# A change to a kernel

A Trainium2 kernel in raw Bass. Each change is traced through the code before it is run; then its result is given, and at the end why.

## The inputs

From the reference program:

~~~python
kernel_name = 'mk_sandwich_d1_jaxref_r8_c51f67'
~~~

The reference program's inputs, by name, type and shape:

~~~text
L0_attn_hidden_states: float32 [1, 1024, 256]
L0_attn_q_a_w: float32 [192, 256]
L0_attn_q_a_ln_w: float32 [192]
L0_attn_q_b_w: float32 [3072, 192]
L0_attn_kv_a_w: float32 [1088, 256]
L0_attn_kv_a_ln_w: float32 [64]
L0_attn_kv_b_w: float32 [4096, 64]
L0_attn_o_w: float32 [256, 2048]
L0_attn_sp_q_w: float32 [256, 256]
L0_attn_sp_k_w: float32 [256, 256]
L0_attn_sp_v_w: float32 [256, 256]
L0_attn_sp_o_w: float32 [256, 256]
L0_attn_gate_w: float32 [2, 256]
L0_attn_gate_b: float32 [2]
L0_ffn_up_kernel: float32 [256, 1024]
L0_ffn_up_bias: float32 [1024]
L0_ffn_down_kernel: float32 [1024, 256]
L0_ffn_down_bias: float32 [256]
~~~

## The kernel

This version passes the check below. Parts that the changes do not touch are left out, as marked.

~~~python
from contextlib import ExitStack
import numpy as np
import concourse.bass as bass
from concourse import mybir
F32 = mybir.dt.float32
F32R = mybir.dt.float32r
I32 = mybir.dt.int32
ALU = mybir.AluOpType
ACT = mybir.ActivationFunctionType
AX = mybir.AxisListType.X
P = 128
S, HID = 1024, 256
H, NOPE, ROPE, DV = 16, 128, 64, 128
DQ = NOPE + ROPE
QR, LAT = 192, 64
# ... lines 16 to 18 left out
NK = HID // P
NP = H // 2
HALF = 512
# ... lines 22 to 25 left out
def prologue(nc, a, d, g, sem):
    jobs = [("w1T", k) for k in range(NK)] + [("xT", k, 0) for k in range(NK)] + [("spT", 0)]
# ... lines 28 to 32 left out
    index = {j: n for n, j in enumerate(jobs)}
# ... lines 34 to 36 left out
    by_act = [j in act_jobs for j in jobs]
    with ExitStack() as ctx:
        def sb(name, shape, dt=F32):
            return ctx.enter_context(nc.sbuf_tensor(name, shape, dt))
        bank = [ctx.enter_context(nc.psum_tensor(f"a_bank{i}", [P, HALF], F32)) for i in range(8)]
# ... lines 42 to 67 left out
        ident, cpair, gates, xT, wst = g["ident"], g["cpair"], g["gates"], g["ctx67"], g["wst"]
# ... lines 69 to 77 left out
        ev_act = sem("ev_act")
        ev_dve = sem("ev_dve")
# ... lines 80 to 95 left out
        def evacuated(eng, n):
            for s, flag in ((ev_act, True), (ev_dve, False)):
                count = sum(b == flag for b in by_act[:n + 1])
                if count:
                    eng.wait_ge(s, count)
# ... lines 101 to 111 left out
        def sync_program(sp):
# ... lines 113 to 124 left out
            for h in range(2):
                rows = heads[NOPE:DQ].rearrange("d (n two) r -> d n two r", two=2)[:, :, h, :]
                at = slice(64 * h, 64 * h + 64)
                sp.dma_start(wpe[at, :, 0:QR], rows).then_inc(s_wpe, 16)
                sp.dma_start(wpe[at, :, QR:256], rows[:, :, P:QR]).then_inc(s_wpe, 16)
            sp.dma_start(lnq[:, :], a["q_a_ln_w"].rearrange("(a n) -> a n", a=1).broadcast_to((P, QR))).then_inc(s_ln, 16)
            sp.dma_start(lnkv[:, :], a["kv_a_ln_w"].rearrange("(a n) -> a n", a=1).broadcast_to((P, LAT))).then_inc(s_ln, 16)
            sp.dma_start(gate_b[:, :], a["gate_b"].rearrange("(a n) -> a n", a=1).broadcast_to((P, 2))).then_inc(s_ln, 16)
# ... lines 133 to 145 left out
        def pool_program(pool):
            own = [0]
            def link(ins):
                own[0] += 1
                ins.then_inc(pool_own, 1)
# ... lines 151 to 157 left out
            for q in range(2):
# ... lines 159 to 169 left out
                pool.tensor_tensor(g["xl"][:, q, :], xT[:, q, :], g["xh"][:, q, :].bitcast(F32),
                                   ALU.subtract).then_inc(xl_ready, 1)
        def tensor_program(pe):
            def transposes(n, blocks):
                at = 0
                for src in blocks:
                    k, m = src.shape[0], src.shape[1]
                    mm = pe.transpose(bank[n % 8][0:m, at:at + k], src, ident[0:k, 0:k])
                    at += k
                mm.then_inc(pe_job, 1)
# ... lines 180 to 259 left out
        def scalar_program(act):
            for n, job in enumerate(jobs):
                if job[0] in split:
# ... lines 263 to 265 left out
                    act.activation(hi_of(job), bank[n % 8][:, :], ACT.Copy).then_inc(hi_ready, 1)
                elif by_act[n]:
                    act.wait_ge(pe_job, n + 1)
                    act.activation(*plain(n), ACT.Copy).then_inc(ev_act, 1)
# ... lines 270 to 276 left out
                if job in (("proj1", 3), ("proj1", 7)):
                    k = job[1] // 4
                    evacuated(act, index[("xT", k, 1)])
                    act.activation(g["xh"][:, k, :], xT[:, k, :], ACT.Copy).then_inc(xh_ready, 1)
# ... lines 281 to 283 left out
                if job == ("lat1", 0):
                    evacuated(act, n)
                    act.activation(wst[:, 0, 0:6, :].rearrange("p c j -> p (c j)"),
                                   wall[0][:, 0, :, :].rearrange("p c j -> p (c j)"), ACT.Copy).then_inc(w0_hi, 1)
        def vector_program(dve):
            own = [0]
            def link(ins):
                own[0] += 1
                ins.then_inc(dve_own, 1)
# ... lines 293 to 301 left out
            for q in range(2):
                dve.wait_ge(rstd_ready, q + 1)
                for t in range(4 * q, 4 * q + 4):
                    dve.tensor_scalar(xn[:, t, :], xn[:, t, :], mv[:, t, 0:1], rstd[:, t:t + 1],
                                      ALU.subtract, ALU.mult).then_inc(xn_ready, 1)
            def normalise(q):
                dve.wait_ge(rms_ready, q + 1)
                if q == 0:
                    dve.wait_ge(s_ln, 48)
                for t in range(4 * q, 4 * q + 4):
                    dve.scalar_tensor_tensor(cpair[:, t, :, :],
                                             m1[:, t, QR:QR + LAT].unsqueeze(1).broadcast_to((P, 2, LAT)), rms[:, 1, t:t + 1],
                                             lnkv[:, :].unsqueeze(1).broadcast_to((P, 2, LAT)), ALU.mult, ALU.mult)
                for t in range(4 * q, 4 * q + 4):
                    ins = dve.scalar_tensor_tensor(m1[:, t, 0:QR], m1[:, t, 0:QR], rms[:, 0, t:t + 1],
                                                   lnq[:, :], ALU.mult, ALU.mult)
                link(ins)
                four = slice(4 * q, 4 * q + 4)
                dve.tensor_copy(m1[:, four, QR:256], m1[:, four, P:QR]).then_inc(norm_ready, 1)
            for n, job in enumerate(jobs):
                kind = job[0]
                if kind in split:
# ... lines 324 to 326 left out
                    if kind == "qm1T":
                        dve.tensor_tensor(hi[64:P, :], src[64:P, :], hi[64:P, :].bitcast(F32),
                                          ALU.subtract).then_inc(ev_dve, 1)
                    else:
                        lo = (sp_stage(job)[1] if kind == "spqk" else
                              g["kyl" if kind == "cT" else "qm0l"][:, half_of(job[1])])
                        dve.tensor_tensor(lo, src[:, :], hi.bitcast(F32), ALU.subtract).then_inc(ev_dve, 1)
                elif not by_act[n]:
                    dve.wait_ge(pe_job, n + 1)
                    dve.tensor_copy(*plain(n)).then_inc(ev_dve, 1)
                if kind == "proj1" and job[1] % 4 == 3:
# ... lines 338 to 344 left out
                    if q:
# ... lines 346 to 349 left out
                        dve.tensor_tensor(gl[:, :, :], gl[:, :, :], gmax[:, :].unsqueeze(2).broadcast_to((P, NT, 2)),
                                          ALU.subtract).then_inc(logits, 1)
# ... lines 352 to 360 left out
                if job == ("lat1", 0):
                    dve.wait_ge(w0_hi, 1)
                    dve.tensor_tensor(wst[:, 0, 6:12, :].rearrange("p c j -> p (c j)"),
                                      wall[0][:, 0, :, :].rearrange("p c j -> p (c j)"),
                                      wst[:, 0, 0:6, :].rearrange("p c j -> p (c j)").bitcast(F32),
                                      ALU.subtract).then_inc(w0_lo, 1)
        done = {"evacuated": evacuated, "index": index, "last": len(jobs) - 1, "w0_lo": w0_lo, "xh_ready": xh_ready,
# ... lines 368 to 433 left out
def attention(nc, a, d, g, sem, done):
# ... lines 435 to 437 left out
    x_index = {}
# ... lines 439 to 443 left out
    with ExitStack() as ctx:
        def sb(name, shape, dt=F32):
            return ctx.enter_context(nc.sbuf_tensor(name, shape, dt))
        NX = 3
        xb = [ctx.enter_context(nc.psum_tensor(f"xb{i}", [P, 2, HALF], F32)) for i in (1, 2)]
        pvm = ctx.enter_context(nc.psum_tensor("pvm", [P, HALF], F32))
        pvp = ctx.enter_context(nc.psum_tensor("pvp", [P, HALF], F32))
        xb.insert(0, ctx.enter_context(nc.psum_tensor("xb0", [P, 2, HALF], F32)))
# ... lines 452 to 456 left out
        ep = sb("ep", [P, 8, HALF])
        acc = sb("acc", [P, 2, HALF])
        pq = sb("pq", [P, 2, 2, HALF], F32R)
        with nc.sbuf_tensor("pk_f", [P, 2, 2, S], F32) as pk_f:
            pass
        pk = sb("pk", [P, 2, 2, S], F32R)
# ... lines 463 to 465 left out
        mr = sb("mr", [P, S], F32R)
# ... lines 467 to 470 left out
        ctxr = sb("ctxr", [P, HALF])
        sums = sb("sums", [P, HALF])
        pvr = sb("pvr", [P, HALF])
        prec = sb("prec", [P, HALF])
        rs = sb("rs", [P, 2 * HALF // P])
        prs = sb("prs", [P, 4 * HALF // P])
        amax = sb("amax", [P, S // 32])
        inv = sb("inv", [P, S // 32])
        wraw = sb("wraw", [P, 6, P])
        ident, cpair, xT = g["ident"], g["cpair"], g["ctx67"]
        spT = pattern_weights(g)
        SK = [(0, 0, 1), (0, 1, 0), (0, 1, 1), (1, 1, 0), (1, 1, 1)]
        sk_out = [tuple(g[n][:, 1, h * HALF:(h + 1) * HALF] for n in names) for names, h in (
# ... lines 484 to 486 left out
        oT = ep[:, :, :].rearrange("p a b -> p (a b)").rearrange("p (h n) -> p h n", n=HID)
        wv = acc[:, :, :].rearrange("p a b -> p (a b)").rearrange("p (h l) -> p h l", l=LAT)
        spo_nat = [t[:, 0:HID] for t in (ctxr, sums)]
# ... lines 490 to 502 left out
        x_ready = sem("x_ready")
# ... lines 504 to 530 left out
        ctx_ready = sem("ctx_ready")
# ... lines 532 to 548 left out
        ctx_back = sem("ctx_back")
        pat_back = [sem(f"pat_back{i}") for i in range(2)]
        DIRECT = 2 * NP - 2
        PDIRECT = NP - 2
        NSTACK = 12
        QUANTIZE, SIGN = QSTEPS + 2, 15
        NBACK = 4 + 1 + 4 * PDIRECT + DIRECT
        LAST = ORDER[3]
        def x_bank(v, tile):
            return xb[x_index[(v, *tile)] % NX]
        def x_wait(eng, v, tile):
            eng.wait_ge(x_ready, x_index[(v, *tile)] + 1)
        def x_emptied(eng, v, tile):
# ... lines 562 to 565 left out
            n = sum(t[1] not in ("T", "M") and (t[1] in BY_ACT) == kind and i <= x_index[(v, *tile)]
                    for t, i in x_index.items())
# ... lines 568 to 570 left out
        def order_of(v, u):
            return 4 * v + ORDER.index(u)
        def half_of(i):
            return slice(i * HALF, (i + 1) * HALF)
        def weights_at(v, s):
            return v + 1 < NP and s == (9 if v else 13)
        def sync_program(sp):
            def load_stacks(v, parts=(0, 1)):
                quad, b = v // 2, v % 2
                for w in parts:
                    cols = slice(0, S) if w else half_of(v % 2)
# ... lines 582 to 596 left out
            def load_minus_one(b):
                sp.wait_ge(sel_set, 3)
                for j in range(2):
                    row = 64 * j + 3 * PD
                    sp.dma_start(pk[row:row + 1, b, :, :].rearrange("p t (c n) -> p (t c) n", n=P).bitcast(F32),
                                 sel[64 * j:64 * j + 1, :].bitcast(F32).unsqueeze(1).broadcast_to((1, 2 * S // P, P))
# ... lines 603 to 608 left out
            def first_slot():
                sp.wait_ge(done["sp_stored"], 96)
                sp.wait_ge(done["pe_job"], done["index"][("pe1T", 1)] + 1)
# ... lines 612 to 614 left out
                sp.wait_ge(done["w_stored"], 16)
                sp.wait_ge(done["w0_lo"], 1)
                sp.dma_start(o_nat, a["o_w"].rearrange("(m p) n -> p m n", p=P)).then_inc(ow_in, 16)
                sp.wait_ge(done["pe_job"], done["last"] + 1)
                sp.dma_start(wv, a["kv_b_w"].rearrange("(h d) l -> d h l", d=NOPE + DV)[NOPE:NOPE + DV]
                             ).then_inc(ow_in, 16)
                done["store_weights"](sp, 1)
# ... lines 622 to 632 left out
                for q in range(4):
                    sp.dma_start(d["vp"][q].rearrange("p (t n) -> p t n", t=NT),
                                 vf.rearrange("p (t n) -> p t n", n=HID)[:, :, 64 * q:64 * q + 64]).then_inc(vstored, 16)
# ... lines 636 to 666 left out
            def load_late(c):
                rows = a["ffn_down"].rearrange("(k p) n -> p k n", p=P)[:, 4 * (c - 2):4 * (c - 1), :]
                sp.dma_start(late[c - 2].rearrange("p (k n) -> p k n", n=HID), rows).then_inc(late_in[c - 2], 16)
# ... lines 670 to 679 left out
            def gather(n):
                v, i = n // 2 + 1 + n % 2, n % 2
                x_emptied(sp, v, ("S", i))
# ... lines 683 to 685 left out
            def spread(n):
# ... lines 687 to 689 left out
                for h in range(2):
                    sp.dma_start(sums[64 * h:64 * h + 64, :], d["rec"][n, h:h + 1, :].broadcast_to((64, HALF))
# ... lines 692 to 698 left out
            def spread_pattern(it):
                sp.wait_ge(prec_done, it + 1)
                sp.dma_start(d["prec"][it].rearrange("h (p c) -> (h p) c", p=32), prs[:, :]).then_inc(prec_stored, 16)
                if it:
                    sp.wait_ge(pat_ready, it)
                    sp.wait_ge(pat_stored, 16 * min(it, PDIRECT))
                    if it == NP - 1:
                        sp.wait_ge(pat_back[0], 64)
# ... lines 707 to 709 left out
                for hh in range(4):
                    sp.dma_start(prec[32 * hh:32 * hh + 32, :], d["prec"][it, hh:hh + 1, :].broadcast_to((32, HALF))
                                 ).then_inc(prec_in, 16)
            def load_weights_back():
                for j in range(4):
                    sp.dma_start((rot if j < 2 else rc)[:, j % 2, :], d["vo"][j]).then_inc(ctx_back, 16)
                sp.dma_start(g["xh"][:, 0, :].bitcast(F32), d["ffn"]).then_inc(ctx_back, 16)
                load_late(2)
                load_late(3)
            def load_patterns(its):
                for it in its:
                    sp.wait_ge(pat_stored, 16 * (it + 1))
                    for hh in range(4):
                        at = 64 * (it // 2 % 2) + PD * hh
                        sp.dma_start(pattern_tile(g, it // 4, it % 2)[at:at + PD, :],
                                     d["pat"][it, 32 * hh:32 * hh + PD, :]).then_inc(ctx_back, 16)
            def move_pattern(it):
                sp.wait_ge(pat_ready, it + 1)
                for hh in range(4):
                    at = 64 * (it // 2 % 2) + PD * hh
                    sp.dma_start(pattern_tile(g, it // 4, it % 2)[at:at + PD, :],
                                 prec[32 * hh:32 * hh + PD, :]).then_inc(pat_back[it - PDIRECT], 16)
            def load_contexts(pairs):
                for pair in pairs:
                    sp.wait_ge(ctx_stored, 16 * (2 * pair + 2))
                    for half in range(2):
                        sp.dma_start(context_tile(g, pair)[:, half_of(half)], d["ctx"][pair, :, half_of(half)]
                                     ).then_inc(ctx_back, 16)
# ... lines 738 to 741 left out
            for v in slots:
# ... lines 743 to 780 left out
                if 2 <= v <= NP:
                    sp.wait_ge(ctx_ready, 2 * (v - 2) + 2)
                    sp.dma_start(d["ctx"][v - 2, :, HALF:S], ctxr[:, :]).then_inc(ctx_stored, 16)
# ... lines 784 to 799 left out
                if v == NP:
# ... lines 801 to 803 left out
                    done["load_residual"](sp)
                if v == NP + 1:
                    move_pattern(NP - 1)
                    done["load_biases"](sp)
# ... lines 808 to 811 left out
                if 1 <= v < NP:
                    sp.wait_ge(ctx_ready, 2 * (v - 1) + 1)
                    sp.dma_start(d["ctx"][v - 1, :, 0:HALF], ctxr[:, :]).then_inc(ctx_stored, 16)
# ... lines 815 to 818 left out
            sp.wait_ge(ctx_back, 16 * NBACK)
            for s in pat_back:
                sp.wait_ge(s, 64)
        def pool_program(pool):
            pool.wait_ge(done["pe_job"], done["last"] + 1)
            done["evacuated"](pool, done["last"])
            pool.wait_ge(done["s_const"], 32)
# ... lines 826 to 844 left out
            def rope_lo_of(v, u):
# ... lines 846 to 849 left out
                pool.tensor_tensor(lo[:, v % 2, half], rc[:, n % 2, :], hi[:, v % 2, half].bitcast(F32),
                                   ALU.subtract).then_inc(rope_lo, 1)
            def add(it, s):
# ... lines 853 to 857 left out
                if kt == 1:
                    if q == 1:
                        x_wait(pool, it + 1, ("S", 0))
                    elif it >= 1:
                        x_wait(pool, it + 1, ("S", 1))
# ... lines 863 to 879 left out
        def scalar_program(act):
            def produce(v, u):
                tile, n = x_bank(v, ("P", u)), order_of(v, u)
# ... lines 883 to 887 left out
                act.activation(raw[:, n % 2, :], tile[:, 0, :], ACT.Copy).then_inc(raw_ready, 1)
                if u < 2:
                    act.activation(qyh[:, v % 2, half_of(u)], tile[:, 1, :], ACT.Copy).then_inc(lat_hi, 1)
            def x_tile(v, tile):
# ... lines 892 to 898 left out
                elif kind == "sk":
                    if i == 0:
                        act.wait_ge(done["sp_stored"], 96)
                    if i == 4:
                        act.wait_ge(sk_stored[0], 32)
                    act.activation(sk_out[i][0], src[:, 0, :], ACT.Copy).then_inc(sk_hi, 1)
                elif kind == "sv":
                    act.activation(vf[:, half_of(i)], src[:, 0, :], ACT.Copy).then_inc(x_act, 1)
# ... lines 907 to 920 left out
                elif kind == "oT":
                    if i == 0:
                        act.wait_ge(done["w_stored"], 32)
                    to = oT[:, 2 * i:2 * i + 2, :] if i < 8 else g["spoT"][:, :, :]
                    act.activation(to.rearrange("p h n -> p (h n)"), src[:, 0, :], ACT.Copy).then_inc(x_act, 1)
                elif kind == "vo":
                    act.activation(vo_out[i][:, :], src[:, 0, :], ACT.Copy).then_inc(x_act, 1)
                elif kind == "S":
                    n = 2 * (v - 2) + 1 if i else 2 * (v - 1)
                    if n:
                        act.wait_ge(ctx_ready, n)
                    act.activation(sums[:, :], src[:, 0, :], ACT.Copy).then_inc(x_act, 1)
            def rope_hi_of(v, u):
# ... lines 934 to 936 left out
                act.activation(to, rc[:, n % 2, :], ACT.Copy).then_inc(rope_hi, 1)
            for v in slots:
                it = v - 1
                for s in range(NS):
                    if s == 1 and v >= 2 or s == 9 and 1 <= v <= NP:
                        n = 2 * (v - 2) + 1 if s == 1 else 2 * it
                        act.wait_ge(pvm_done, NT * (n + 1))
                        if n:
                            act.wait_ge(ctx_ready, n)
# ... lines 946 to 948 left out
                        act.activation(ctxr[:, :], pvm[:, :], ACT.Copy).then_inc(ctx_out, 1)
                    if s == 2 and v >= 2:
# ... lines 951 to 953 left out
                        act.activation(pvr[:, :], pvp[:, :], ACT.Copy).then_inc(pat_out, 1)
# ... lines 955 to 958 left out
                    if weights_at(v, s):
                        act.wait_ge(wraw_in, 16 * (v + 1))
                        act.activation(wst[:, (v + 1) % 2, 0:6, :].rearrange("p c j -> p (c j)"),
                                       wraw[:, :, :].rearrange("p c j -> p (c j)"), ACT.Copy).then_inc(w_hi, 1)
        def vector_program(dve):
            def produce(v, u):
                tile, n = x_bank(v, ("P", u)), order_of(v, u)
# ... lines 966 to 969 left out
                if n == 0:
                    dve.wait_ge(done["s_const"], 32)
                if u < 2:
                    dve.tensor_tensor(rc[:, n % 2, :], tile[:, 0, :], g["cos"][:, half], ALU.mult).then_inc(cos_done, 1)
                    dve.wait_ge(lat_hi, 2 * v + u + 1)
                    dve.tensor_tensor(qyl[:, v % 2, half], tile[:, 1, :], qyh[:, v % 2, half].bitcast(F32),
                                      ALU.subtract).then_inc(x_dve, 1)
                else:
                    dve.tensor_tensor(rc[:, n % 2, :], tile[:, 0, :], g["cos"][:, half], ALU.mult).then_inc(x_dve, 1)
            def x_tile(v, tile):
# ... lines 980 to 982 left out
                if kind == "sk":
                    hi, lo = sk_out[i]
                    dve.wait_ge(sk_hi, i + 1)
                    dve.tensor_tensor(lo, x_bank(v, tile)[:, 0, :], hi.bitcast(F32), ALU.subtract).then_inc(x_dve, 1)
# ... lines 987 to 1010 left out
            def main_division(n):
# ... lines 1012 to 1017 left out
                dve.tensor_tensor(to, ctxr[:, :], sums[:, :], ALU.mult).then_inc(ctx_ready, 1)
# ... lines 1019 to 1039 left out
            def link(ins):
                links[0] += 1
                ins.then_inc(q_own, 1)
# ... lines 1043 to 1045 left out
            def quantize(c, step):
                spread = lambda t: t[:, :].unsqueeze(2).broadcast_to((P, S // 32, 32))
# ... lines 1048 to 1102 left out
            for v in range(NP + 1):
                for s in range(NS):
# ... lines 1105 to 1107 left out
                    if weights_at(v, s):
                        dve.wait_ge(w_hi, v + 1)
                        dve.tensor_tensor(wst[:, (v + 1) % 2, 6:12, :].rearrange("p c j -> p (c j)"),
                                          wraw[:, :, :].rearrange("p c j -> p (c j)"),
                                          wst[:, (v + 1) % 2, 0:6, :].rearrange("p c j -> p (c j)").bitcast(F32),
                                          ALU.subtract).then_inc(w_lo, 1)
                    for _ in range(quantized_at(v, s)):
                        if q_step < 4 * QSTEPS:
                            quantize(*divmod(q_step, QSTEPS))
                            q_step += 1
            def last_quantized():
                for step in range(q_step, 4 * QSTEPS):
                    quantize(*divmod(step, QSTEPS))
            return {"main_reciprocal": main_reciprocal, "main_division": main_division, "last_quantized": last_quantized,
                    "pattern_reciprocal": pattern_reciprocal, "pattern_division": pattern_division}
        def tensor_program(pe):
# ... lines 1124 to 1127 left out
            def paired(out, pairs, rows):
                for n, (w, x) in enumerate(pairs):
                    for h in range(2):
                        at = slice(64 * h, 64 * h + rows)
                        mm = pe.matmul(out[:, h, :], w[at, :], x[at, :], start=(n == 0), stop=(n == len(pairs) - 1))
                return mm
            def main_scores(it, s, out):
                q, kt, b = s // NT, s % NT, it % 2
                keys, queries = slice(kt * P, (kt + 1) * P), half_of(q)
# ... lines 1137 to 1175 left out
            def x_tile(v, tile):
                kind, i = tile
                n = x_index[(v, *tile)]
# ... lines 1179 to 1181 left out
                else:
                    done["evacuated"](pe, done["last"] - 6 + 2 * n)
# ... lines 1184 to 1187 left out
                elif kind == "P":
                    if i == ORDER[0] and v:
                        pe.wait_ge(w_lo, v)
                    if v == 0:
                        if i == ORDER[0]:
                            pe.wait_ge(done["w0_lo"], 1)
                        if i < 2:
                            done["evacuated"](pe, done["index"][("qm1T", i)])
                        else:
                            pe.wait_ge(done["xh_ready"], 2)
                            pe.wait_ge(done["xl_ready"], 2)
                    hi, lo = ([wst[:, b, 6 * part + c, :] for c in range(6)] for part in range(2))
                    half = half_of(i % 2)
                    if i < 2:
                        qm0h, qm0l, qm1 = g["qm0h"][:, half], g["qm0l"][:, half], g["qm1"][:, half]
                        qm1u = g["qm1u"][:, half]
                        for part, upper in enumerate((qm1, qm1u)):
                            at = slice(64 * part, 64 * part + 64)
# ... lines 1206 to 1211 left out
                    else:
                        pairs = []
                        for k in range(NK):
# ... lines 1215 to 1222 left out
                elif kind == "mm":
# ... lines 1224 to 1228 left out
                    queries, keys = slice(q * HALF + t, (q + 1) * HALF, 4), half_of(kt)
                    mm = paired(out, [(qxh[:, pair % 2, queries], kxh[:, pair % 2, keys]),
                                      (qyh[:, pair % 2, queries], kyh[:, keys])], 64)
                elif kind == "sk":
                    w, m, h = SK[i]
                    mm = passes(out[:, 0, :], [(spT[w][:, k, m * P:(m + 1) * P], xT[:, k, half_of(h)])
                                               for k in range(NK)])
                elif kind == "sv":
                    for j in range(2):
                        t = 2 * i + j
                        mm = passes(out[:, 0, j * HID:(j + 1) * HID],
                                    [(xT[:, k, t * P:(t + 1) * P], spT[2][:, k, :]) for k in range(NK)])
# ... lines 1241 to 1251 left out
                elif kind == "vo":
                    x_emptied(pe, 0, ("oT", 8))
                    for j in range(2):
                        for h in range(2):
                            hd = 2 * (2 * i + j) + h
                            mm = pe.matmul(out[64 * h:64 * h + 64, 0, j * HID:(j + 1) * HID], wv[:, hd, :],
                                           oT[:, hd, :], start=True, stop=True)
                elif kind == "S":
# ... lines 1260 to 1266 left out
                mm.then_inc(x_ready, 1)
# ... lines 1268 to 1274 left out
                        main_values(v - 1, s - 1)
                    if s == 1 and v >= 2:
                        pattern_values(v - 2, NT - 1)
                    if s >= 3 and s % 2 and 1 <= v <= NP:
                        pattern_values(v - 1, (s - 3) // 2)
    last_in = [max((i, t) for t, i in x_index.items() if i % NX == place)[1] for place in range(NX)]
    def bank_emptied(pe, n):
        if n in (4, 5):
            pe.wait_ge(*((ctx_out, 2 * NP) if n == 4 else (pat_out, NP)))
# ... lines 1284 to 1290 stand in the diff
    if pair >= 6:
        return g["ctx67"][:, pair - 6, :]
    return g[PAIRED[pair]][:, 0, :].bitcast(F32)
def pattern_tile(g, quads, half):
    n = 2 * quads + half
    return g["wst"][:, n // 3, 4 * (n % 3):4 * (n % 3) + 4, :].rearrange("p c j -> p (c j)").bitcast(F32)
def output_projection(pe, g, out, t):
    half, tq = divmod(t, 4)
    for j in range(NP):
        vo = g["rot" if j < 4 else "rc"][:, j // 2 % 2, j % 2 * HID:(j % 2 + 1) * HID]
        pe.matmul(out[:, 0:HID], context_tile(g, j)[:, t * P:(t + 1) * P], vo, start=(j == 0), stop=(j == NP - 1))
    for j in range(2):
        mm = pe.matmul(out[:, HID:2 * HID], pattern_tile(g, j, half)[:, tq * P:(tq + 1) * P],
                       g["spoT"][:, j, :], start=(j == 0), stop=(j == 1))
    return mm
def epilogue(nc, a, d, g, sem, done, out):
    finals = [range(0, 4), range(4, 6), range(6, 8)]
# ... lines 1308 to 1318 stand in the diff
            return ctx.enter_context(nc.sbuf_tensor(name, shape, dt))
        banks = [ctx.enter_context(nc.psum_tensor(f"c_bank{i}", [P, HALF], F32)) for i in range(8)]
        bank = [banks[(n + FIRST_BANK) % 8] for n in range(8)]
        wup, wdn = g["xh"], g["xl"][:, :, :].rearrange("p a b -> p (a b)").rearrange("p (k n) -> p k n", n=HID)
        spare = [g[t][:, 1, :] for t in PAIRED] + [g["kyh"][:, :], g["kyl"][:, :]]
        spare = [t[:, h * HALF:(h + 1) * HALF] for t in spare for h in range(2)]
        hhi, hlo = spare[:8], spare[8:]
# ... lines 1326 to 1339 stand in the diff
        scrap = sb("scrap", [P, 1])
        ident, gates = g["ident"], g["gates"]
# ... lines 1342 to 1348 stand in the diff
        ya_added = sem("ya_added")
        var_ready = sem("var_ready")
        gelu_out = sem("gelu_out")
        rstd_ready = sem("c_rstd_ready")
        x2_ready = sem("x2_ready")
        pool_own = sem("c_pool_own")
        x2_hi = sem("x2_hi")
        h_hi = [sem(f"h_hi{i}") for i in range(2)]
        h_lo = [sem(f"h_lo{i}") for i in range(2)]
        y_ready = sem("y_ready")
# ... lines 1359 to 1366 stand in the diff
            if count:
                eng.wait_ge(gelu_out, count)
                last = [j for j in jobs[:n + 1] if j[0] == "up" and j[1:] in hi_by_act]
                eng.wait_ge(h_hi[0], len(last))
        hi_by_act = [(q, m) for q in range(2) for m in range(8) if q == 0 or m % 2 == 0]
        def wait_hi(eng, q, m):
            flag = (q, m) in hi_by_act
            n = sum(((j, k) in hi_by_act) == flag for j in range(2) for k in range(8) if 8 * j + k <= 8 * q + m)
            eng.wait_ge(h_hi[0 if flag else 1], n)
        def load_residual(sp):
# ... lines 1377 to 1383 stand in the diff
            for t in range(NT):
                sp.wait_ge(y_ready, t + 1)
                sp.dma_start(o[:, t, :], x2[:, t, :]).then_inc(stored, 16)
            sp.wait_ge(stored, 16 * NT)
        def pool_program(pool):
            def root(n):
                kind, tiles = order[n]
                some = rstd[:, kind, tiles[0]:tiles[-1] + 1]
                pool.wait_ge(var_ready, n + 1)
                pool.tensor_scalar(some, mv[:, kind, tiles[0]:tiles[-1] + 1, 1], 1e-5, None, ALU.add).then_inc(pool_own, 1)
                pool.wait_ge(pool_own, n + 1)
                pool.tensor_tensor(some, some, g["mhalf"][:, 0:len(tiles)], ALU.pow).then_inc(rstd_ready, 1)
# ... lines 1396 to 1401 stand in the diff
            lo_of_gelu(0, 3)
            root(14)
# ... lines 1404 to 1418 stand in the diff
                    evacuated(pe, n - 8)
                else:
                    done["bank_emptied"](pe, (n + FIRST_BANK) % 8)
                if kind == "o":
                    t = job[1]
                    if t == 0:
                        pe.wait_ge(*done["ctx_back"])
                    if t % 4 == 0:
                        pe.wait_ge(done["ctx_ready"], 2 * NP - 1 + t // 4)
                        pe.wait_ge(done["pat_back"][t // 4], 64)
                    output_projection(pe, g, o, t).then_inc(job_done, 1)
                elif kind == "xT":
                    k, q = job[1:]
                    pe.wait_ge(x2_ready, 4 * q + 4)
                    transposes(n, [x2[:, 4 * q + j, k * P:(k + 1) * P] for j in range(4)])
                elif kind == "up":
                    q, m = job[1:]
                    half = slice(q * HALF, (q + 1) * HALF)
                    evacuated(pe, index[("xT", 1, q)])
                    for i, (k, x) in enumerate([(k, x) for k in range(NK) for x in (x2h, x2l)]):
# ... lines 1439 to 1461 stand in the diff
                    t = job[1]
                    if t >= 4:
                        act.wait_ge(ya_added, t - 3)
                    act.activation(ya[:, t % 4, :], o[:, HID:2 * HID], ACT.Copy, scale=gates[:, t, 1:2]).then_inc(ya_scaled, 1)
                if kind == "xT":
                    k, q = job[1:]
                    act.activation(x2h[:, k, q * HALF:(q + 1) * HALF], o[:, :], ACT.Copy).then_inc(x2_hi, 1)
# ... lines 1469 to 1475 stand in the diff
                    act.activation(hf[:, m % NHF, :], o[:, :], ACT.Gelu_apprx_tanh, bias=ub[:, m:m + 1]).then_inc(gelu_out, 1)
                    if (q, m) in hi_by_act:
                        if q and m == 0:
# ... lines 1479 to 1489 stand in the diff
                count[0] += 1
                ins.then_inc(own, 1)
                dve.wait_ge(own, count[0])
            def bn_stats(tiles, srcs):
                for t, s in zip(tiles, srcs):
                    ins = dve.bn_stats(stats[:, t, :], s)
                link(ins)
            def bn_aggregate(kind, tiles):
                for t in tiles:
                    ins = dve.bn_aggr(mv[:, kind, t, :], stats[:, t, :])
                ins.then_inc(var_ready, 1)
            def normalise(kind, tiles, dsts, srcs):
                dve.wait_ge(rstd_ready, order.index((kind, tiles)) + 1)
                for t, dst, s in zip(tiles, dsts, srcs):
                    ins = dve.tensor_scalar(dst, s, mv[:, kind, t, 0:1], rstd[:, kind, t:t + 1], ALU.subtract, ALU.mult)
                return ins
            def mix(t):
                n, y = index[("o", t)], ya[:, t % 4, :]
                dve.wait_ge(ya_scaled, t + 1)
                dve.scalar_tensor_tensor(y, bank[n % 8][:, 0:HID], gates[:, t, 0:1], y, ALU.mult, ALU.add).then_inc(ev_dve, 1)
                evacuated(dve, n)
                bn_stats([t], [y])
                bn_aggregate(0, [t])
            def first_norm(t):
                y, r = ya[:, t % 4, :], res[:, t, :]
                link(normalise(0, range(t, t + 1), [y], [y]))
                if t == 0:
                    dve.wait_ge(res_in, 16)
                dve.tensor_tensor(r, r, y, ALU.add).then_inc(ya_added, 1)
                dve.wait_ge(ya_added, t + 1)
                bn_stats([t], [r])
                bn_aggregate(1, [t])
            def second_norm(t):
# ... lines 1523 to 1542 stand in the diff
            def lo_of_input(q):
                for k in range(NK):
                    n = index[("xT", k, q)]
                    half = slice(q * HALF, (q + 1) * HALF)
                    dve.wait_ge(x2_hi, 2 * q + k + 1)
                    dve.tensor_tensor(x2l[:, k, half], bank[n % 8][:, :], x2h[:, k, half].bitcast(F32),
                                      ALU.subtract).then_inc(ev_dve, 1)
            def split_gelu(q, m):
                if (q, m) not in hi_by_act:
                    dve.wait_ge(gelu_out, 8 * q + m + 1)
                    if q and m == 1:
                        dve.wait_ge(job_done, index[("down", 0, 1)] + 1)
                    dve.tensor_copy(hhi[m], hf[:, m % NHF, :]).then_inc(h_hi[1], 1)
                if m % 2 == 0:
                    wait_hi(dve, q, m)
                    dve.tensor_tensor(hlo[m], hf[:, m % NHF, :], hhi[m].bitcast(F32), ALU.subtract).then_inc(h_lo[0], 1)
# ... lines 1559 to 1565 left out
            second_norm(0)
            first_norm(1)
            attention_rest["pattern_division"](NP - 1)
            for t in range(2, 6):
                mix(t)
                second_norm(t - 1)
                if t == 5:
                    lo_of_input(0)
                first_norm(t)
# ... lines 1575 to 1580 stand in the diff
            second_norm(6)
            first_norm(7)
            split_gelu(0, 4)
# ... lines 1584 to 1593 stand in the diff
NAMES = {
    "x": "L0_attn_hidden_states", "q_a_w": "L0_attn_q_a_w", "q_a_ln_w": "L0_attn_q_a_ln_w",
    "q_b_w": "L0_attn_q_b_w", "kv_a_w": "L0_attn_kv_a_w", "kv_a_ln_w": "L0_attn_kv_a_ln_w",
    "kv_b_w": "L0_attn_kv_b_w", "o_w": "L0_attn_o_w", "sp_q_w": "L0_attn_sp_q_w",
    "sp_k_w": "L0_attn_sp_k_w", "sp_v_w": "L0_attn_sp_v_w", "sp_o_w": "L0_attn_sp_o_w",
    "gate_w": "L0_attn_gate_w", "gate_b": "L0_attn_gate_b", "ffn_up": "L0_ffn_up_kernel",
    "up_bias": "L0_ffn_up_bias", "ffn_down": "L0_ffn_down_kernel", "down_bias": "L0_ffn_down_bias",
}
def build(nc, a, out):
    def scratch(name, shape, dt=F32):
        return nc.dram_tensor(name, shape, dt, kind="Internal").ap()
    d = {
        "wst": scratch("wst_d", (NP, P, 6 * P)),
        "spqk": scratch("spqk_d", (2, 2, HID, S)),
        "vp": scratch("vp_d", (4, P, NT * 64)),
        "ctx": scratch("ctx_d", (NP, P, S)),
        "pat": scratch("pat_d", (NP, P, HALF)),
        "vo": scratch("vo_d", (4, P, HALF)),
        "ffn": scratch("ffn_d", (P, S)),
        "sign": scratch("sign_d", (2, P, S)),
        "rec": scratch("rec_d", (2 * NP, 2, HALF)),
        "prec": scratch("prec_d", (NP, 4, HALF)),
    }
    with ExitStack() as ctx:
        def sb(name, shape, dt=F32):
            return ctx.enter_context(nc.sbuf_tensor(name, shape, dt))
        g = {"ident": sb("ident", [P, P]), "gates": sb("gates", [P, NT, 2]), "mhalf": sb("mhalf", [P, 2 * NT])}
        with ExitStack() as inner:
            def sbi(name, shape, dt=F32):
                return inner.enter_context(nc.sbuf_tensor(name, shape, dt))
# ... lines 1624 to 1628 left out
            g |= two_types({"qm0h": [P, S], "qm0l": [P, S], "qm1": [P, S]})
            g["qm1u"] = sbi("qm1u", [P, S], F32R)
            g |= {
                "cos": sbi("cos", [P, S]), "sin": sbi("sin", [P, S]),
                "cpair": sbi("cpair", [P, NT, 2, LAT]),
                "xh": sbi("xh", [P, NK, S], F32R), "xl": sbi("xl", [P, NK, S], F32R),
                "kyh": sbi("kyh", [P, S], F32R), "kyl": sbi("kyl", [P, S], F32R),
            }
            g |= two_types({n: [P, 2, S] for n in PAIRED})
            g |= two_types({"work": [P, 2, S]})
            g |= {"ctx67": g["work_f"], "wst": sbi("wst", [P, 2, NW, P], F32R)}
            phase = inner.enter_context(ExitStack())
            def sem(name):
                return phase.enter_context(nc.semaphore(name))
            before, done = prologue(nc, a, d, g, sem)
            g |= {
                "raw": sbi("raw", [P, 2, HALF]), "rot": sbi("rot", [P, 2, HALF]), "rc": sbi("rc", [P, 2, HALF]),
                "em": sbi("em", [P, 8, HALF]), "spoT": sbi("spoT", [P, 2, HID]),
            }
            after = attention(nc, a, d, g, sem, done)
            last = epilogue(nc, a, d, g, sem, done, out)
            block = phase.enter_context(nc.Block())
            @block.sync
            def _(sp):
                before[0](sp)
                after[0](sp)
                last[0](sp)
            @block.gpsimd
            def _(pool):
                before[1](pool)
                after[1](pool)
                last[1](pool)
            @block.tensor
            def _(pe):
                before[2](pe)
                after[2](pe)
                last[2](pe)
            @block.scalar
            def _(act):
                before[3](act)
                after[3](act)
                last[3](act)
            @block.vector
            def _(dve):
                before[4](dve)
                last[4](dve, after[4](dve))
            phase.close()
def constants():
# ... lines 1677 to 1683 left out
    angle = np.outer(inv_freq, np.arange(S, dtype=f32)).astype(f32)
# ... lines 1685 to 1687 left out
def kernel(**inputs):
# ... lines 1689 to 1692 left out
    for short, name in NAMES.items():
        v = np.ascontiguousarray(inputs[name])
        if short in ("up_bias", "down_bias"):
# ... lines 1696 to 1700 left out
    out = nc.dram_tensor("out_0", (1, S, HID), F32, kind="ExternalOutput").ap()
# ... lines 1702 to 1704 left out
~~~

## The check

Each version is built for the chip and then run in the instruction-level simulator with its race detector on. The run must end, and the outputs must be finite and agree with the reference within bounds. A version can fail by a data race, a semaphore race, a deadlock, NaN or inf, wrong values, a read of memory that it has not written, or a refusal by the build. The simulator fills memory that was never written with NaN and refuses most reads of bytes that still belong to an earlier tile.

## Change 1, to the kernel above

~~~diff
--- before.py
+++ after.py
@@ -1284,7 +1284,7 @@
         else:
             v, *tile = last_in[{0: 1, 1: 2, 3: 0}[n // 2]]
             x_emptied(pe, v, tuple(tile))
-    done |= {"bank_emptied": bank_emptied, "ctx_back": (ctx_back, 16 * NBACK), "ctx_ready": ctx_ready, "pat_back": pat_back}
+    done |= {"scores_done": (x_ready, x_index[(NP + 1, "S", 1)] + 1), "bank_emptied": bank_emptied, "ctx_back": (ctx_back, 16 * NBACK), "ctx_ready": ctx_ready, "pat_back": pat_back}
     return sync_program, pool_program, tensor_program, scalar_program, vector_program
 PAIRED = ("kxh", "kxl", "qxh", "qxl", "qyh", "qyl")
 def context_tile(g, pair):
@@ -1308,11 +1308,9 @@
     order = [(kind, range(t, t + 1)) for t in range(NT) for kind in range(2)] + [(2, tiles) for tiles in finals]
     jobs = [("o", t) for t in range(6)] + [("xT", k, 0) for k in range(NK)] + [("o", 6)]
     jobs += [("up", 0, m) for m in range(4)] + [("o", 7)] + [("up", 0, m) for m in range(4, 8)]
-    jobs += [("down", 0, 0)] + [("xT", k, 1) for k in range(NK)] + [("down", 0, 1)] + [("up", 1, m) for m in range(8)]
-    jobs += [("yT", j) for j in range(2)] + [("down", 1, m) for m in range(2)]
-    jobs += [("yT", 2 + j) for j in range(2)]
+    jobs += [("down", 0, j) for j in range(2)] + [("xT", k, 1) for k in range(NK)]
+    jobs += [("up", 1, m) for m in range(8)] + [("down", 1, j) for j in range(2)]
     index = {j: n for n, j in enumerate(jobs)}
-    by_act = [j[0] == "down" for j in jobs]
     FIRST_BANK = 6
     with ExitStack() as ctx:
         def sb(name, shape, dt=F32):
@@ -1326,14 +1324,16 @@
         NHF = 4
         x2h = sb("x2h", [P, NK, S], F32R)
         x2l = sb("x2l", [P, NK, S], F32R)
-        yT = sb("yT", [P, 2, HALF])
+        rows = sb("bias_rows", [P, HID])
+        rows_hi = sb("bias_rows_hi", [P, HID], F32R)
+        bias = sb("bias_parts", [P, HID], F32R)
+        both = sb("bias_ones", [P, HID], F32R)
         res = sb("res", [P, NT, HID])
         hf = sb("hf", [P, NHF, HALF])
         ya = sb("ya", [P, 4, HID])
         yf = sb("yf", [P, 4, HID])
         x2 = sb("x2", [P, NT, HID])
         ub = sb("ub", [P, 8])
-        db = sb("db", [P, 2])
         stats = sb("c_stats", [P, NT, 6])
         mv = sb("c_mv", [P, 3, NT, 2])
         rstd = sb("c_rstd", [P, 3, NT])
@@ -1342,7 +1342,10 @@
         res_in = sem("res_in")
         bias_in = sem("bias_in")
         job_done = sem("c_pe_job")
-        ev_act = sem("c_ev_act")
+        ev_down = sem("ev_down")
+        cleared_bias = sem("cleared_bias")
+        row_hi = sem("row_hi")
+        row_set = sem("row_set")
         ev_dve = sem("c_ev_dve")
         own = sem("c_own")
         ya_scaled = sem("ya_scaled")
@@ -1359,8 +1362,8 @@
         stored = sem("stored")
         ups = [j[0] == "up" for j in jobs]
         def evacuated(eng, n):
-            for s, flag in ((ev_act, True), (ev_dve, False)):
-                count = sum(b == flag and not u for b, u in zip(by_act[:n + 1], ups[:n + 1]))
+            for s, kinds in ((ev_down, ("down",)), (ev_dve, ("o", "xT"))):
+                count = sum(j[0] in kinds for j in jobs[:n + 1])
                 if count:
                     eng.wait_ge(s, count)
             count = sum(ups[:n + 1])
@@ -1377,7 +1380,9 @@
             sp.dma_start(res[:, :, :], a["x"].rearrange("b (t p) n -> p (b t) n", p=P)).then_inc(res_in, 16)
         def load_biases(sp):
             sp.dma_start(ub[:, :], a["up_bias"]).then_inc(bias_in, 16)
-            sp.dma_start(db[:, :], a["down_bias"]).then_inc(bias_in, 16)
+            for r in (0, 32):
+                sp.dma_start(rows[r:r + 1, :].rearrange("o (m p) -> o m p", p=P), a["down_bias"].rearrange("p m -> m p").unsqueeze(0),
+                             allow_slow_non_contiguous=True).then_inc(bias_in, 16)
         done |= {"load_residual": load_residual, "load_biases": load_biases}
         def sync_program(sp):
             o = out.rearrange("b (t p) n -> p (b t) n", p=P)
@@ -1396,6 +1401,13 @@
             def lo_of_gelu(q, m):
                 wait_hi(pool, q, m)
                 pool.tensor_tensor(hlo[m], hf[:, m % NHF, :], hhi[m].bitcast(F32), ALU.subtract).then_inc(h_lo[1], 1)
+            pool.wait_ge(*done["scores_done"])
+            pool.memset(bias[:, :].bitcast(F32), 0.0).then_inc(cleared_bias, 1)
+            pool.memset(both[:, :].bitcast(F32), 0.0).then_inc(cleared_bias, 1)
+            pool.wait_ge(cleared_bias, 2)
+            for r in (0, 32):
+                pool.memset(both[r:r + 1, :].bitcast(F32), 1.0).then_inc(cleared_bias, 1)
+            pool.wait_ge(cleared_bias, 4)
             for n in range(14):
                 root(n)
             lo_of_gelu(0, 1)
@@ -1404,15 +1416,40 @@
             lo_of_gelu(0, 5)
             root(15)
             lo_of_gelu(0, 7)
+            root(16)
             for m in (1, 3, 5, 7):
                 lo_of_gelu(1, m)
-            for n in range(16, 19):
+            for n in range(17, 19):
                 root(n)
         def tensor_program(pe):
             def transposes(n, blocks):
                 for j, src in enumerate(blocks):
                     mm = pe.transpose(bank[n % 8][:, j * P:(j + 1) * P], src, ident[:, :])
                 mm.then_inc(job_done, 1)
+            def down_products(n, q):
+                def parts(t, ks):
+                    out = bank[(n + t // 2) % 8][:, t % 2 * HID:(t % 2 + 1) * HID]
+                    tokens = slice(t * P, (t + 1) * P)
+                    for k in ks:
+                        pe.matmul(out, hhi[k][:, tokens], wdn[:, k, :], start=False, stop=False)
+                        mm = pe.matmul(out, hlo[k][:, tokens], wdn[:, k, :], start=False, stop=(k == 7 and t % 2 == 1))
+                    return mm
+                if q == 0:
+                    pe.wait_ge(row_set, 2)
+                    pe.wait_ge(cleared_bias, 4)
+                for j in range(2):
+                    pe.matmul(bank[(n + j) % 8][:, :], both[0:64, 0:P], bias[0:64, :].unsqueeze(1).broadcast_to((64, 2, HID)),
+                              start=True, stop=False)
+                for k in range(6):
+                    pe.wait_ge(h_lo[k % 2], 4 * q + k // 2 + 1)
+                    for t in range(4):
+                        parts(t, (k,))
+                for k in (6, 7):
+                    pe.wait_ge(h_lo[k % 2], 4 * q + k // 2 + 1)
+                for j in range(2):
+                    for t in (2 * j, 2 * j + 1):
+                        mm = parts(t, (6, 7))
+                    mm.then_inc(job_done, 1)
             for n, job in enumerate(jobs):
                 kind, o = job[0], bank[n % 8]
                 if n >= 8:
@@ -1439,23 +1476,15 @@
                         mm = pe.matmul(o[:, :], wup[:, k, m * P:(m + 1) * P], x[:, k, half], start=(i == 0), stop=(i == 3))
                     mm.then_inc(job_done, 1)
                 elif kind == "down":
-                    q, m = job[1:]
-                    for k in range(8):
-                        if m == 0:
-                            pe.wait_ge(h_lo[k % 2], 4 * q + k // 2 + 1)
-                        pe.matmul(o[:, :], wdn[:, k, m * P:(m + 1) * P], hhi[k], start=(k == 0), stop=False)
-                        mm = pe.matmul(o[:, :], wdn[:, k, m * P:(m + 1) * P], hlo[k], start=False, stop=(k == 7))
-                    mm.then_inc(job_done, 1)
-                elif kind == "yT":
-                    q, j = divmod(job[1], 2)
-                    pe.wait_ge(ev_act, sum(by_act[:index[("down", q, 1)] + 1]))
-                    transposes(n, [yT[:, m, (2 * j + t) * P:(2 * j + t + 1) * P] for t in range(2) for m in range(2)])
+                    if job[2] == 0:
+                        evacuated(pe, n - 7)
+                        down_products(n, job[1])
         def scalar_program(act):
             ups = 0
             act.activation(scrap[:, :], g["mhalf"][:, 0:1], ACT.Gelu_apprx_tanh)
             for n, job in enumerate(jobs):
                 kind, o = job[0], bank[n % 8]
-                if kind == "yT":
+                if kind == "down":
                     continue
                 act.wait_ge(job_done, n + 1)
                 if kind == "o":
@@ -1469,7 +1498,10 @@
                 elif kind == "up":
                     q, m = job[1:]
                     if ups == 0:
-                        act.wait_ge(bias_in, 32)
+                        act.wait_ge(bias_in, 48)
+                        act.wait_ge(cleared_bias, 1)
+                        act.activation(bias[0:1, :], rows[0:1, :], ACT.Copy).then_inc(row_set, 1)
+                        act.activation(rows_hi[32:33, :], rows[32:33, :], ACT.Copy).then_inc(row_hi, 1)
                     if ups >= NHF:
                         t = ups - NHF
                         act.wait_ge(h_lo[t % 2], t // 2 + 1)
@@ -1479,11 +1511,6 @@
                             act.wait_ge(job_done, index[("down", 0, 1)] + 1)
                         act.activation(hhi[m], o[:, :], ACT.Gelu_apprx_tanh, bias=ub[:, m:m + 1]).then_inc(h_hi[0], 1)
                     ups += 1
-                elif kind == "down":
-                    q, m = job[1:]
-                    if q:
-                        act.wait_ge(job_done, index[("yT", 1)] + 1)
-                    act.activation(yT[:, m, :], o[:, :], ACT.Identity, bias=db[:, m:m + 1]).then_inc(ev_act, 1)
         def vector_program(dve, attention_rest):
             count = [0]
             def link(ins):
@@ -1523,20 +1550,19 @@
                 normalise(1, range(t, t + 1), [x2[:, t, :]], [res[:, t, :]]).then_inc(x2_ready, 1)
             def final_norm(i, stage):
                 tiles = finals[i]
-                srcs = [bank[index[("yT", t // 2)] % 8][:, t % 2 * HID:(t % 2 + 1) * HID] for t in tiles]
+                srcs = [bank[index[("down", t // 4, t // 2 % 2)] % 8][:, t % 2 * HID:(t % 2 + 1) * HID] for t in tiles]
                 y = [yf[:, t % 4, :] for t in tiles]
-                last = index[("yT", tiles[-1] // 2)]
+                last = index[("down", tiles[-1] // 4, tiles[-1] // 2 % 2)]
                 if stage == 0:
                     dve.wait_ge(job_done, last + 1)
                     bn_stats(tiles, srcs)
                     bn_aggregate(2, tiles)
                 elif stage == 1:
-                    ins = normalise(2, tiles, y, srcs)
-                    ins.then_inc(ev_dve, 1)
+                    normalise(2, tiles, y, srcs).then_inc(ev_down, 1)
                     if i == 0:
-                        evacuated(dve, last - 1)
-                        dve.engine_nop().then_inc(ev_dve, 1)
-                    evacuated(dve, last)
+                        dve.wait_ge(ev_down, 1)
+                        dve.engine_nop().then_inc(ev_down, 1)
+                    dve.wait_ge(ev_down, i + 2)
                 elif stage == 2:
                     for t in tiles:
                         dve.tensor_tensor(x2[:, t, :], res[:, t, :], yf[:, t % 4, :], ALU.add).then_inc(y_ready, 1)
@@ -1575,6 +1601,9 @@
             mix(6)
             second_norm(5)
             first_norm(6)
+            dve.wait_ge(row_hi, 1)
+            dve.wait_ge(cleared_bias, 1)
+            dve.tensor_tensor(bias[32:33, :], rows[32:33, :], rows_hi[32:33, :].bitcast(F32), ALU.subtract).then_inc(row_set, 1)
             split_gelu(0, 0)
             split_gelu(0, 2)
             mix(7)
@@ -1584,10 +1613,12 @@
             second_norm(7)
             split_gelu(0, 6)
             lo_of_input(1)
-            for m in range(8):
+            final_norm(0, 0)
+            split_gelu(1, 0)
+            final_norm(0, 1)
+            for m in range(1, 8):
                 split_gelu(1, m)
-            for stage in range(3):
-                final_norm(0, stage)
+            final_norm(0, 2)
             for i, stage in ((1, 0), (2, 0), (1, 1), (1, 2), (2, 1), (2, 2)):
                 final_norm(i, stage)
     return sync_program, pool_program, tensor_program, scalar_program, vector_program
~~~

### Trace

1. Hunks in order.
 - End of `attention`: adds `scores_done`, an `x_ready` wait target for `("S", 1)` of slot `NP + 1`.
 - `jobs`: the two `down` jobs become adjacent, the `yT` jobs go, and `by_act` goes.
 - Tensors: `yT` and `db` go; `rows`, `rows_hi`, `bias`, `both` (each `[P, HID]`) come.
 - Semaphores: `ev_act` goes; `ev_down`, `cleared_bias`, `row_hi`, `row_set` come.
 - `evacuated`: counts `down` on `ev_down`, and `o` and `xT` on `ev_dve`.
 - `load_biases`: two row loads into partitions 0 and 32 of `rows`.
 - Pool: memsets of `bias` and `both`; `root(16)` moves ahead of `lo_of_gelu(1, m)`.
 - PE: `down_products` puts tokens on PSUM partitions, two banks per q; the `yT` transposes go.
 - ACT: skips `down`, writes `bias[0:1]` and `rows_hi[32:33]`, waits for `bias_in` 48.
 - DVE: `final_norm` reads the `down` banks and increments `ev_down`; it writes `bias[32:33]`; the tail is reordered to `final_norm(0, 0)`, `split_gelu(1, 0)`, `final_norm(0, 1)`, then m = 1 to 7.

2. New job numbers. `o` 0 to 5 are 0-5; `xT` of q = 0 are 6 and 7; `o` 6 is 8; `up(0, 0..3)` are 9-12; `o` 7 is 13; `up(0, 4..7)` are 14-17; `down(0, 0)` and `down(0, 1)` are 18 and 19; `xT` of q = 1 are 20 and 21; `up(1, 0..7)` are 22-29; `down(1, 0)` and `down(1, 1)` are 30 and 31. Banks are n % 8: `down(0, ·)` uses 2 and 3, `down(1, ·)` uses 6 and 7.

3. Space: `yT` was 2 × 512 × 4 = 4096 bytes per partition and `db` 8. The new tensors take 4 × 1024 = 4096. The total falls by 8 bytes.

4. Are both banks free when `down_products` starts? For n = 18 the loop calls `evacuated(pe, 10)` and the branch adds `evacuated(pe, n - 7)`, job 11, the earlier user of bank 3. For n = 30 these are jobs 22 and 23. Both banks are covered.

5. Accumulation. The bias matmul covers the whole 512-column bank with `start=True`, and every product after it has `start=False`. By the Trainium skill's PSUM page, `first_mm` clears the bank's bits and overwrites, and later matmuls add where bits are set. The two 256-column halves therefore accumulate onto the bias. `both[0:64]` has ones in rows 0 and 32 only, so the product is the hi row plus the lo row.

6. Bias operands. ACT waits for `bias_in` 48 = 16 (`ub`) + 2 × 16 and for `cleared_bias` 1. Can that 1 come from the `both` memset rather than the `bias` memset? Both are Pool memsets issued in sequence with no wait between them, and the GPSIMD page says consecutive Pool instructions are not a barrier between cores; yet completion needs all eight cores, and queue order on Pool is FIFO. The point remains minor. PE waits for `row_set` 2 and `cleared_bias` 4, which covers all writes.

7. `rows` and the other small tensors overlay memory of the attention phase; no finding rests on it.

8. `ev_down` increments: `final_norm(0, 1)` gives 1, then the `engine_nop` after `dve.wait_ge(ev_down, 1)` gives 2; i = 1 gives 3 and i = 2 gives 4. The waits `i + 2` are 2, 3, 4. The count of four matches the four `down` jobs.

9. Pool order against the DVE. `root(16)` waits for `var_ready` 17, incremented by `final_norm(0, 0)`. That needs `job_done` 20, hence `h_lo` of q = 0, whose Pool part ends with `lo_of_gelu(0, 7)` just before `root(16)`. No cycle arises there.

10. Who now waits for `ev_down`? The bank reuse asks it late: `up(1, 4)` is n = 26, whose `evacuated(pe, 18)` counts one `down`, and n = 27 counts two. Those fit a `final_norm(0, 1)` placed after `split_gelu(1, 0)`. But the `up` branch has another call, untouched by the diff: `evacuated(pe, index[("xT", 1, q)])`. What does it ask for at q = 1?

11. `index[("xT", 1, 1)]` is 21. Inside, `count = sum(j[0] in kinds for j in jobs[:n + 1])` over jobs 0-21 includes jobs 18 and 19, so the `down` count is 2 and PE executes a wait for `ev_down` >= 2. This occurs before the first matmul of `up(1, 0)`, job 22. At q = 0 the index is 7 and no `down` is counted, so the first half passes.

12. Who raises `ev_down` to 2? Only `final_norm(0, 1)` on DVE. Its queue order is `lo_of_input(1)`, `final_norm(0, 0)`, `split_gelu(1, 0)`, `final_norm(0, 1)`. Can `split_gelu(1, 0)` finish before `up(1, 0)`? `(1, 0)` is in `hi_by_act` since m % 2 == 0, so the copy branch is skipped; `m % 2 == 0` leads to `wait_hi(dve, 1, 0)`. The flag is true and the count is 8 for q = 0 plus 1, giving `h_hi[0]` >= 9.

13. The ninth `h_hi[0]` increment is the ACT activation into `hhi[0]` for job 22. ACT reaches it after `act.wait_ge(job_done, n + 1)` = 23. `job_done` is 22 after job 21, and the 23rd comes only from the last matmul of `up(1, 0)`.

14. The ring closes: PE at job 22 waits for `ev_down` 2; DVE holds that behind `h_hi[0]` 9; ACT holds that behind `job_done` 23; PE gives 23 only after job 22. Does another increment reach any of them? `ev_down` is incremented only in `final_norm`, and the printed `h_hi[0]` increments are ACT's, one per `hi_by_act` entry. None breaks the ring.

15. In the old code the same call counted only `down(0, 0)`, through `ev_act`, which ACT raised from its own evacuation into `yT` without any part of `up(1, ·)`. The new counter moved to DVE behind a q = 1 step, so the ring is new.

16. Ranking. The cycle does not depend on timing: every schedule reaches job 22 and stops. The Pool memset ordering and the overlays are at most possible faults. The forecast is a deadlock at `up(1, 0)`, with PE, ACT and DVE waiting on each other.

Verdict before the run: it deadlocks (chance of passing: 3 in 100).

### Result

The version deadlocked.

~~~text
DeadlockException: Deadlock detected!
simulate(): machine quiescent with 19 timeline(s) still parked — deadlock:
  core 0 I-10014: parked on SemWait { wait: SyncWait { sync_type: semaphore, id: 219, ant_name: Some("h_hi0"), wait_mode: sem_ge_imm, wait_value: Some(9), wait_reg: None }, receive_overhead_ns: 7 }
  core 0 I-1633: parked on SemWait { wait: SyncWait { sync_type: semaphore, id: 220, ant_name: Some("h_hi1"), wait_mode: sem_ge_imm, wait_value: Some(1), wait_reg: None }, receive_overhead_ns: 35 }
[cut]
~~~

## Trying a fix

Steps 11 to 14 found this. `h_hi0` >= 9 is DVE's wait in `split_gelu(1, 0)`; `h_hi1` >= 1 is Pool's in `lo_of_gelu(1, 1)`, stuck behind it. The rest is cut. `up` needs only `x2h` and `x2l`, so PE should count `ev_dve` alone.

~~~diff
--- before.py
+++ after.py
@@ -1472,5 +1472,5 @@
                     q, m = job[1:]
                     half = slice(q * HALF, (q + 1) * HALF)
-                    evacuated(pe, index[("xT", 1, q)])
+                    pe.wait_ge(ev_dve, sum(j[0] in ("o", "xT") for j in jobs[:index[("xT", 1, q)] + 1]))
                     for i, (k, x) in enumerate([(k, x) for k in range(NK) for x in (x2h, x2l)]):
                         mm = pe.matmul(o[:, :], wup[:, k, m * P:(m + 1) * P], x[:, k, half], start=(i == 0), stop=(i == 3))
~~~

The waits become `ev_dve` 8 and 12, the latter supplied by `lo_of_input(1)` before any q = 1 GELU. Bank reuse stays guarded by `evacuated(pe, n - 8)`, and the dropped GELU counts are covered by the `h_lo` waits of `down_products`. Jobs 26 and 27 ask for `ev_down` 1 and 2, which DVE can now reach. The remaining risk is a hidden race or wrong value in the second half or the bias overlays; no space changes. Chance of passing: 85 in 100.

The patched version passed the check.

The run confirms the cure; the patched version was not run on a chip. No part of the change is given up, and the bank waits still order the reuse of the banks. "`up` needs only `x2h` and `x2l`" is too narrow: the matmul also reads `wup[:, k, m * P:(m + 1) * P]` and writes bank `o`. The printed PE branches show no other place with this ring. The bias hunks passed together with the rest and were not tested alone.

## Why change 1 failed

The deciding rule comes from the code: waits that form a cycle can never be met, whatever the timing. In the earlier kernel the same call counted, of the `down` jobs, only `down(0, 0)`. ACT raised that count through `ev_act` from its own evacuation, with no part of `up(1, 0)` in front of it. A chip would hang too (not run).

The trace in hindsight. The forecast before the run was right, by the right cause. Steps 10 to 14 decided it, and their numbers recount correctly. Step 6 called the `cleared_bias` point minor; the patched version has the same lines and passed in the simulator, which settles nothing about the chip. Step 7 left the overlays open; the patched version keeps those too.

To carry over. When jobs are reordered or a counter moves to another engine, recompute every call of a helper that counts all jobs up to an index, unchanged calls included, and check that the new signal does not depend on work behind that wait.
